# A change to a kernel

A Trainium2 kernel in raw Bass. Each change is traced through the code before it is run; then its result is given, and at the end why.

## The inputs

The reference program's inputs, by name, type and shape:

~~~text
x: float32 [1250, 768]
src: int32 [41250]
dst: int32 [41250]
L0_gnn_Wsrc: float32 [2, 768, 768]
L0_gnn_bsrc: float32 [2, 768]
L0_gnn_Wdst: float32 [2, 768, 768]
L0_gnn_bdst: float32 [2, 768]
L0_gnn_attn: float32 [2, 8, 96]
L0_gnn_ln_w: float32 [2, 768]
L0_gnn_ln_b: float32 [2, 768]
L0_gnn_on_w: float32 [768]
L0_gnn_on_b: float32 [768]
L0_mix_W_qkv: float32 [768, 2304]
L0_mix_b_qkv: float32 [2304]
L0_mix_W_out: float32 [768, 768]
L0_mix_b_out: float32 [768]
L0_ffn_in_weight: float32 [384, 768]
L0_ffn_in_bias: float32 [384]
L0_ffn_out_weight: float32 [384, 768]
~~~

## The kernel

This version passes the check below. Parts that the changes do not touch are left out, as marked.

~~~python
from contextlib import ExitStack, contextmanager
import concourse.bass as bass
from concourse import mybir
F32, BF16, I32 = mybir.dt.float32, mybir.dt.bfloat16, mybir.dt.int32
ALU, ACT, AX = mybir.AluOpType, mybir.ActivationFunctionType, mybir.AxisListType
P = 128
N, D, E = 1250, 768, 41250
LAYERS, H = 2, 8
HD = D // H
NT = -(-N // P)
FULL = N // P
LAST = N - FULL * P
KC = D // P
HALF = D // 2
HK = P // H
HW = HD + 1
QUAD = 4
HX = HD + QUAD
TX = H * HX
HM = 4
HH = H // HM
# ... lines 22 to 25 left out
S = 32
QS = P // S
QS_BITS = 2
NS = NT * QS
# ... lines 30 to 36 left out
BANK = 512
FAR = 1e30
TINY = 1e-30
SLOPE = 0.2
# ... lines 41 to 49 left out
class Link:
    def __init__(self, engine, sem, at=0):
        self.engine, self.sem, self.at = engine, sem, at
    def __call__(self, instruction):
        self.at = self.at + 1
        instruction.then_inc(self.sem, 1)
        self.engine.wait_ge(self.sem, self.at)
def allocator(nc, ctx):
    def sb(name, shape, dtype=F32):
        return ctx.enter_context(nc.sbuf_tensor(name, shape, dtype))
    return sb
# ... lines 61 to 63 left out
        sems = [ctx.enter_context(nc.semaphore(name)) for name in names]
# ... lines 65 to 67 left out
            def _(sp):
                for s in sems:
                    sp.sem_clear(s)
def rows_of(ap, t):
    return ap[:, bass.ds(t, 1), :].rearrange("p o d -> p (o d)")
# ... lines 73 to 77 left out
    def __init__(self, sb, name, sems, count=NT):
        self.count = count
        self.stats = sb(name + "_stats", [P, 2 * count, 6])
        self.mean = sb(name + "_mean", [P, count])
        self.dev = sb(name + "_dev", [P, count, 4])
        self.var = sb(name + "_var", [P, count])
        self.rstd = sb(name + "_rstd", [P, count])
        self.work = sb(name + "_work", [P, count])
        self.stats_done, self.order, self.applied = sems
    @classmethod
    def names(cls, name):
        return [f"{name}_{s}" for s in cls.SIGNALS]
    def vector(self, dve, data, gain=None, offset=None):
        with dve.Fori(0, NT) as t:
            for half in range(2):
                dve.bn_stats(rows_of(self.stats, t * 2 + half),
                             rows_of(data[:, :, half * HALF:(half + 1) * HALF], t)).then_inc(self.stats_done, 1)
        dve.wait_ge(self.stats_done, 2 * NT)
        self.scales(Link(dve, self.order))
        self.apply(dve, data, gain, offset)
# ... lines 98 to 100 left out
        means, spreads = groups[:, :, :, 1], groups[:, :, :, 2]
# ... lines 102 to 111 left out
        for _ in range(ROOT_STEPS):
# ... lines 113 to 130 left out
def sort_edges(src, dst, nc, iota_p, src_pad, dst_pad, unsorted, src_raw, dst_raw, **_):
    C = RAW // ME
    with nc.If(nc.values_load(unsorted[0:1, 0:1], min_val=0, max_val=E) > 0):
        with ExitStack() as ctx:
# ... lines 135 to 144 left out
            ps = ctx.enter_context(nc.psum_tensor("so_ps", [P, G], F32))
# ... lines 146 to 186 left out
                def _(act):
                    with act.Fori(0, C) as c:
                        act.wait_ge(placed, c + 1)
                        act.wait_ge(place_seen, c + 1)
                        act.activation(place[:], ps[:], ACT.Copy).then_inc(place_ready, 1)
# ... lines 192 to 235 left out
        at = j * NM
# ... lines 237 to 246 left out
        ident=sb("ident", [P, P]),
# ... lines 248 to 250 left out
        nodes=sb("nodes", [P, NT, D]),
# ... lines 252 to 271 left out
        x_mix=dram("x_mix", [P, NT * D]),
    )
def by_head(ap):
    return ap.rearrange("p (g h r) -> p h g r", h=H, r=QUAD)
# ... lines 276 to 280 left out
JOINED, ALONE = ((0, 1), (2, 3)), (4, 5)
# ... lines 282 to 285 left out
def places_of(nc, engine, places, m, macros, count=NS):
# ... lines 287 to 296 left out
def attend(layer, sums, table, attn, local_rows, global_rows, run_flags, src_index, dst_local, first_dst, still_first, block_of, sum_of,
           iota_row, node_of, ident, head_mask, head_rows, quarter_mask, dst_rows, sems, nc, **_):
    with ExitStack() as ctx:
        def sb(name, shape, dtype=F32):
            return ctx.enter_context(nc.sbuf_tensor(f"{name}_{layer}", shape, dtype))
        def psum(name):
            return ctx.enter_context(nc.psum_tensor(f"{name}_{layer}", [P, BANK], F32))
# ... lines 304 to 316 left out
        spread = sb("at_spread", [P, G, H, S])
# ... lines 318 to 320 left out
        scaled = [spread[:].rearrange("p j h d -> p (j h d)")[:, k * HW:(k + 1) * HW] for k in range(HH)]
        turned = [psum(f"at_turned{c}") for c in range(BANKS)]
        heads = psum("at_heads")
        back = psum("at_back")
        total = [psum(f"at_total{b}") for b in range(2)]
# ... lines 326 to 333 left out
        def part(j):
            return total[j // 2][:, j % 2 * HH * HX:(j % 2 + 1) * HH * HX].rearrange("p (k d) -> p k d", k=HH)
        with nc.Block() as block:
# ... lines 337 to 389 left out
                def bend(m, b, c, first=False):
                    if not first:
                        act.wait_ge(heads_done, m)
                    act.wait_ge(turned_done, m * KC + (c + 1))
                    act.activation(relu[c][:], turned[chunk(b, c)][:], ACT.Relu, scale=attn_size[:, c:c + 1]).then_inc(bent, 1)
# ... lines 395 to 516 left out
            def _(dve):
# ... lines 518 to 623 left out
                step(dve.tensor_tensor(apart[:], known[:], first_max[:], ALU.subtract))
# ... lines 625 to 627 left out
                dve.wait_ge(added, NM * ADDS + ADDS)
                at = places_of(nc, mybir.EngineType.DVE, block_of, 0, 1)
                for j in range(1, G):
                    spare = sums[:, NS + j - 1, :].rearrange("p (k d) -> p k d", k=HH)
                    into = sums[:, bass.ds(at[j], 1), :].rearrange("p o (k d) -> p (o k) d", k=HH)
                    for k in range(HH):
                        dve.tensor_scalar(scaled[k], spare[:, k], merge[:, j, 0, k:k + 1], None, ALU.mult).then_inc(firsts, 1)
                    dve.wait_ge(firsts, step.at + HH)
                    for k in range(HH):
# ... lines 637 to 706 stand in the diff
def load_and_mix(x, src, dst, W_qkv, b_qkv, nodes_t, kv, wq, q_bias, wq_loaded, q_bias_loaded, nc, nodes, ident, iota_p, node_of, iota_row,
                 row_valid, head_mask, head_rows, quarter_mask, src_pad, dst_pad, unsorted, **_):
    with ExitStack() as ctx:
        sb = allocator(nc, ctx)
        w = [sb(f"mx_w{s}", [P, KC, D]) for s in range(2)]
# ... lines 712 to 714 left out
        head_of = sb("mx_head_of", [P, HM])
        zeros = sb("mx_zeros", [1, ME], I32)
        here_i, next_i = sb("mx_here_i", [EP, ER], I32), sb("mx_next_i", [EP, ER], I32)
        here, after, falls = sb("mx_here", [EP, ER]), sb("mx_after", [EP, ER]), sb("mx_falls", [EP, ER])
        count, ones = sb("mx_count", [EP, 1]), sb("mx_ones", [EP, P])
        shift = sb("mx_shift", [P, NT])
        turned = ctx.enter_context(nc.psum_tensor("mx_turned", [P, 2 * BANK], F32))
        key_ps = ctx.enter_context(nc.psum_tensor("mx_key_ps", [P, 2, BANK], F32))
        value_ps = ctx.enter_context(nc.psum_tensor("mx_value_ps", [P, 2, BANK], F32))
        kv_ps = ctx.enter_context(nc.psum_tensor("mx_kv_ps", [P, 2, BANK], F32))
# ... lines 725 to 733 left out
        norms = [Norm(sb, f"mx_norm{g}", (stats_done, order, None), n) for g, (_, n) in enumerate(PARTS)]
        with nc.Block() as block:
            @block.sync
            def _(sp):
                def load_x(g):
                    first, last = PARTS[g][0], min(sum(PARTS[g]), FULL)
# ... lines 740 to 773 left out
                def normalize(g):
                    first, n = PARTS[g]
                    act.wait_ge(scaled, g + 1)
                    for t in range(first, first + n):
                        act.activation(nodes[:, t, :], nodes[:, t, :], ACT.Identity, bias=shift[:, t:t + 1],
                                       scale=norms[g].rstd[:, t - first:t - first + 1]).then_inc(node_ready, 1)
                def copy_turned(t):
                    act.wait_ge(turned_done, t + 1)
                    act.activation(nodes_t[:, :, t * P:(t + 1) * P], turned[:, 0:D].rearrange("p (c n) -> p c n", c=KC), ACT.Copy).then_inc(turned_copied, 1)
# ... lines 783 to 805 left out
                def turn(t):
                    pe.wait_ge(node_ready, t + 1)
                    if t:
                        pe.wait_ge(turned_copied, t)
                    for c in range(KC):
                        last = pe.transpose(turned[:, c * P:(c + 1) * P], nodes[:, t, c * P:(c + 1) * P], ident[:])
                    last.then_inc(turned_done, 1)
# ... lines 813 to 925 left out
def mix_queries(W_qkv, nodes_t, kv, mixed_t, wq, q_bias, wq_loaded, q_bias_loaded, out_loads, nc, **_):
    with ExitStack() as ctx:
        sb = allocator(nc, ctx)
# ... lines 929 to 931 left out
        q_ps, num_ps, den_ps = ([ctx.enter_context(nc.psum_tensor(f"mx_{s}_ps{b}", [P, BANK], F32)) for b in range(2)]
                                for s in ("q", "num", "den"))
        zeroed, pair_ready, q_done, q_low, q_exp, q_ready, weighed, q_taken, out_taken, order = ctx.enter_context(signals(nc, ["mx2_" + s for s in (
            "zeroed", "pair_ready", "q_done", "q_low", "q_exp", "q_ready", "weighed", "q_taken", "out_taken", "order")]))
# ... lines 936 to 939 left out
            def _(sp):
                for f in range(2, PAIRS):
                    sp.wait_ge(q_done, (f - 1) * CH)
                    sp.dma_start(wq[f % 2][:], W_qkv[:, f * P:(f + 1) * P].rearrange("(c p) n -> p c n", p=P)).then_inc(wq_loaded[f % 2], 16)
                    if f == 2:
                        for to, what, loaded in out_loads:
                            sp.dma_start(to, what).then_inc(loaded, 16)
# ... lines 947 to 969 left out
            def _(act):
                for k in range(STEPS):
                    size = CUTS[k % CH][1]
                    act.wait_ge(q_low, k + 1)
                    act.activation(low[k % 2][:, 0:size], low[k % 2][:, 0:size], ACT.Exp).then_inc(q_exp, 1)
# ... lines 975 to 1009 left out
def mix_out_and_index(x, dst, w_out, out_bias, offset, out_loaded, mixed_t, total, x_mix, nc, ident, iota_p, node_of, iota_row, src_index,
                      dst_local, first_dst, still_first, block_of, sum_of, src_pad, dst_pad, local_rows, global_rows, run_flags, block_list, **_):
    with ExitStack() as ctx:
        sb = allocator(nc, ctx)
        part = [sb(f"mx_part{b}", [P, KC, P]) for b in range(2)]
        before = sb("ix_before", [1, 1])
        dst_i, dst_f, junk = sb("ix_dst_i", [EP, ER], I32), sb("ix_dst_f", [EP, ER]), sb("ix_junk", [EP, ER])
        count, ones = sb("ix_count", [EP, NS]), sb("ix_ones", [EP, P])
        start = sb("ix_start", [P, NS + 1])
        first = sb("ix_first", [P, NS + 1])
# ... lines 1020 to 1023 left out
        blk, blk_i, shift = sb("ix_blk", [P, COLS]), sb("ix_blk_i", [P, COLS], I32), sb("ix_shift", [P, COLS])
# ... lines 1025 to 1031 left out
        row, same, near, diff = (sb("ix_" + s, [1, NM, G]) for s in ("row", "same", "near", "diff"))
        spare = sb("ix_spare", [1, G])
        runs = sb("ix_runs", [P, COLS, 2, P], BF16)
        ps = ctx.enter_context(nc.psum_tensor("ix_ps", [P, 3, BANK], F32))
        out_ps = [ctx.enter_context(nc.psum_tensor(f"mx_out_ps{b}", [P, 2, BANK], F32)) for b in range(2)]
        part_ready, done, added, summed_up, kept, zeroed = ctx.enter_context(signals(nc, ["mx3_" + s for s in (
            "part_ready", "done", "added", "summed_up", "kept", "zeroed")]))
# ... lines 1039 to 1072 left out
            def _(pool):
                pool.memset(before[:], -2.0).then_inc(before_made, 1)
                pool.wait_ge(base_made, 1)
                for c in range(COLS):
                    for k, pad in enumerate((src_pad, dst_pad)):
                        pool.indirect_dma_start(rows_i[:, c, k, :], None, pad.rearrange("(e o) -> e o", o=1),
                                                bass.IndirectOffsetOnAxis(base_i[:, c:c + 1], 0)).then_inc(gathered, 16)
# ... lines 1080 to 1255 left out
def mix(x, src, dst, W_qkv, b_qkv, W_out, b_out, on_b, k):
    nc = k["nc"]
    with ExitStack() as ctx:
        sb = allocator(nc, ctx)
# ... lines 1260 to 1266 left out
        w_out, out_bias, offset = sb("mx_wo", [P, KC, D]), sb("mx_bo", [P, D]), sb("mx_offset", [P, D])
# ... lines 1268 to 1271 left out
        total = nodes_t[:].rearrange("p c n -> p (c n)").rearrange("p (t d) -> p t d", t=NT)
        mix_out_and_index(x, dst, w_out, out_bias, offset, out_loaded, mixed_t, total, **k)
class RowNorm:
    def __init__(self, sb, name, count):
        self.count = count
        self.total, self.centre, self.spread, self.var, self.rstd, self.work = (
            sb(f"{name}_{s}", [P, count]) for s in ("total", "centre", "spread", "var", "rstd", "work"))
    def scales(self, step):
        dve = step.engine
        step(dve.tensor_scalar(self.var[:], self.spread[:], 1.0 / D, LN_EPS, ALU.mult, ALU.add))
        step(dve.tensor_scalar(self.work[:].bitcast(I32), self.var[:].bitcast(I32), 1, None, ALU.arith_shift_right))
        step(dve.tensor_scalar(self.rstd[:].bitcast(I32), self.work[:].bitcast(I32), -1.0, ROOT_SEED, ALU.mult, ALU.add))
        for _ in range(ROOT_STEPS):
            step(dve.tensor_tensor(self.work[:], self.rstd[:], self.rstd[:], ALU.mult))
# ... lines 1286 to 1299 stand in the diff
             "loaded", "moved", "order", "averaged", "below", "exp_done", "lifted", "settled", "centred", "squared", "shrunk", "finished"))
    def load(self, sp):
        sp.dma_start(self.gain[:], self.ln_w[self.layer:self.layer + 1, :].broadcast_to([P, D])).then_inc(self.loaded, 16)
        sp.dma_start(self.offset[:], self.ln_b[self.layer:self.layer + 1, :].broadcast_to([P, D])).then_inc(self.loaded, 16)
    def move(self, pe, t):
        if t:
            pe.wait_ge(self.averaged, t)
        for k in range(HH):
            for m in range(HM):
                for q in range(QS):
                    last = pe.matmul(self.moved_ps[q * S:(q + 1) * S, k, m * HW:(m + 1) * HW], self.ident[:, m * S:(m + 1) * S],
                                     self.sums[:, q * NT + t, k * HW:(k + 1) * HW], start=True, stop=True)
        last.then_inc(self.moved, 1)
    def heads(self, ap):
        return ap.rearrange("p (k m d) -> p k m d", k=HH, m=HM)
    def take(self, step, t):
# ... lines 1316 to 1319 left out
        inverse = self.inverse[:].rearrange("p (k m) -> p k m", k=HH)
        step(dve.tensor_scalar(inverse, self.moved_ps[:, :, HD:HM * HW:HW], TINY, None, ALU.max))
        step(dve.reciprocal(inverse, inverse))
        if t > 1:
            dve.wait_ge(self.below, t - 1)
            dve.wait_ge(self.lifted, t - 1)
        dve.tensor_tensor(self.heads(self.mean[t % 2][:]), self.moved_ps[:, :, 0:HM * HW].rearrange("p k (m d) -> p k m d", m=HM)[:, :, :, 0:HD],
                          inverse.unsqueeze(3).broadcast_to([P, HH, HM, HD]), ALU.mult).then_inc(self.averaged, 1)
    def bend(self, act, t):
        act.wait_ge(self.averaged, t + 1)
        if t > 1:
            act.wait_ge(self.settled, t - 1)
        act.activation(self.bent[t % 2][:], self.mean[t % 2][:], ACT.Relu, scale=-1.0).then_inc(self.below, 1)
        act.wait_ge(self.below, t + 1)
        act.activation(self.bent[t % 2][:], self.bent[t % 2][:], ACT.Exp, scale=-1.0).then_inc(self.exp_done, 1)
    def lift(self, dve, t):
# ... lines 1336 to 1342 stand in the diff
        norm, i = self.norm_of(t)
        dve.wait_ge(self.exp_done, t + 1)
        dve.wait_ge(self.lifted, t + 1)
        dve.scalar_tensor_tensor(self.nodes[:, t, :], self.bent[t % 2][:], -1.0, self.nodes[:, t, :], ALU.add, ALU.add,
                                 accum_out=norm.total[:, i:i + 1]).then_inc(self.settled, 1)
        dve.wait_ge(self.settled, t + 1)
        dve.tensor_scalar(norm.centre[:, i:i + 1], norm.total[:, i:i + 1], -1.0 / D, None, ALU.mult).then_inc(self.centred, 1)
    def square(self, act, t):
        norm, i = self.norm_of(t)
        act.wait_ge(self.centred, t + 1)
        if t:
            act.wait_ge(self.squared, t)
        act.activation(self.junk[:], self.nodes[:, t, :], ACT.Square, bias=norm.centre[:, i:i + 1], accum_out=norm.spread[:, i:i + 1]).then_inc(self.squared, 1)
    def shrink(self, dve, t):
        norm, i = self.norm_of(t)
        dve.scalar_tensor_tensor(self.nodes[:, t, :], self.nodes[:, t, :], norm.centre[:, i:i + 1], self.gain[:], ALU.add, ALU.mult).then_inc(self.shrunk, 1)
    def close(self, dve, t, total=None):
        norm, i = self.norm_of(t)
# ... lines 1361 to 1368 stand in the diff
            if t + 1 < first + n:
                self.take(step, t + 1)
            self.add(dve, t)
            if t + 1 < first + n:
# ... lines 1373 to 1382 stand in the diff
        self.norms[g].scales(step)
        self.shrink(dve, first)
# ... lines 1385 to 1391 stand in the diff
        name = f"pr{layer}"
        room = sums[:].rearrange("p s d -> p (s d)")[:, 0:KC * D]
        w_src, bias = sb(name + "_w_src", [P, KC, D])[:], [sb(f"{name}_b{s}", [P, D]) for s in range(2)]
        if layer:
            w_dst, kept = room.rearrange("p (c n) -> p c n", c=KC), None
            node_t = [sb(f"{name}_node_t{b}", [P, KC, P])[:] for b in range(2)]
        else:
            w_dst, kept = sb(name + "_w_dst", [P, KC, D])[:], sums[:].rearrange("p s d -> p (s d)")[:, 0:NT * D]
            node_t = [kept[:, t * D:(t + 1) * D].rearrange("p (c n) -> p c n", c=KC) for t in range(NT)]
        attn_lin, prod = sb(name + "_attn_lin", [P, D]), sb(name + "_prod", [P, D])
        src_row = [sb(f"{name}_src_row{b}", [P, TX]) for b in range(2)]
        dst_row = sb(name + "_dst_row", [P, D])
        parts = [sb(f"{name}_parts{b}", [P, SPLIT, D], BF16) for b in range(2)]
        turned = ctx.enter_context(nc.psum_tensor(name + "_turned", [P, 2 * BANK], F32))
        ps = [ctx.enter_context(nc.psum_tensor(f"{name}_ps{b}", [P, 2, BANK], F32)) for b in range(2)]
        moved_ps = ctx.enter_context(nc.psum_tensor(name + "_moved_ps", [P, 2, BANK], F32))
        (src_w_loaded, dst_w_loaded, attn_loaded, attn_ready, bias_loaded, turned_done, node_t_ready, product_done, product_taken, row_ready, order,
         split_ready, split_done, ones_made) = (nc.alloc_semaphore(f"{name}_{s}") for s in (
# ... lines 1410 to 1416 stand in the diff
        with nc.Block() as block:
            @block.gpsimd
            def _(pool):
                for signal in worn:
                    pool.sem_clear(signal)
            @block.sync
            def _(sp):
                def load_w(into, w, loaded):
                    sp.dma_start(into, w[layer].rearrange("(c p) n -> p c n", p=P)).then_inc(loaded, 16)
# ... lines 1426 to 1450 left out
                for b in range(2):
                    sp.wait_ge(row_stored[b], 16 * NT // 2)
                    sp.wait_ge(parts_moved[b], MOVES * NT // 2)
            @block.scalar
            def _(act):
                def copy_turned(i):
                    act.wait_ge(turned_done, i + 1)
                    if i >= len(node_t):
                        act.wait_ge(product_done, i - len(node_t) + 1)
                    act.activation(buffer(i), turned[:, 0:D].rearrange("p (c n) -> p c n", c=KC), ACT.Copy).then_inc(node_t_ready, 1)
                def split(t):
                    if t > 1:
                        act.wait_ge(parts_moved[t % 2], MOVES * (t // 2))
# ... lines 1464 to 1471 stand in the diff
                        for t in range(first, first + n):
                            if t + 1 < first + n:
                                settle.bend(act, t + 1)
                            settle.square(act, t)
# ... lines 1476 to 1486 stand in the diff
                    if settle and t + 1 < NT:
                        copy_turned(NT + t + 1)
                    split(t)
            @block.tensor
            def _(pe):
                def turn(i):
                    t = i % NT
                    if settle and i < NT:
                        pe.wait_ge(settle.finished, t + 1)
                    if i:
                        pe.wait_ge(node_t_ready, i)
                    for c in range(KC):
                        last = pe.transpose(turned[:, c * P:(c + 1) * P], nodes[:, t, c * P:(c + 1) * P], ident[:])
                    last.then_inc(turned_done, 1)
                def product(i, w, moving=None):
# ... lines 1502 to 1505 left out
                    for half in range(2):
                        if half and moving is not None:
                            settle.move(pe, moving)
                        for c in range(KC):
                            last = pe.matmul(ps[i % 2][:, half, 0:HALF], buffer(i)[:, c, :], w[:, c, half * HALF:(half + 1) * HALF],
# ... lines 1511 to 1529 left out
            def _(dve):
# ... lines 1531 to 1538 left out
                def source(t):
                    row = src_row[t % 2]
# ... lines 1541 to 1557 left out
                if settle:
                    settle.part(settling, 0)
                    dve.wait_ge(bias_loaded, 32)
                    dve.wait_ge(attn_ready, 1)
                    settle.part(settling, 1, {4: lambda: source(0), 5: lambda: source(1)})
                    source(2)
                    settle.part(settling, 2, {7: lambda: source(3), 8: lambda: source(4)})
                    for t in range(5, NT):
                        source(t)
                else:
                    dve.wait_ge(bias_loaded, 32)
                    dve.wait_ge(attn_ready, 1)
                    for t in range(NT):
# ... lines 1571 to 1577 stand in the diff
        y = sb("fi_y", [P, NT, D])
        w_in_rows = sb("fi_w_in_rows", [P, HC, D])
        w_in = sb("fi_w_in", [P, KC, HID])
# ... lines 1581 to 1610 stand in the diff
                    sp.dma_start(out[t * P:t * P + n, :], y[0:n, t, :]).then_inc(stored, 16)
# ... lines 1612 to 1623 stand in the diff
                        act.wait_ge(hidden_done, t - 1)
                    act.activation(node_t[t % 2][:], turned[:, 0:D].rearrange("p (c n) -> p c n", c=KC), ACT.Copy).then_inc(node_t_ready, 1)
                def gelu(t):
                    act.wait_ge(hidden_done, t + 1)
                    if t > 1:
# ... lines 1629 to 1650 stand in the diff
                    pe.wait_ge(node_ready, t + 1)
                    if t:
                        pe.wait_ge(node_t_ready, t)
                    for c in range(KC):
                        last = pe.transpose(turned[:, c * P:(c + 1) * P], nodes[:, t, c * P:(c + 1) * P], ident[:])
                    last.then_inc(turned_done, 1)
                def hide(t):
                    pe.wait_ge(node_t_ready, t + 1)
                    if t > 1:
                        pe.wait_ge(hidden_ready, HC * (t - 1))
                    for n in range(HC):
                        for c in range(KC):
                            last = pe.matmul(hidden_ps[t % 2][:, n * P:(n + 1) * P], w_in[:, c, n * P:(n + 1) * P], node_t[t % 2][:, c, :],
                                             start=c == 0, stop=c == KC - 1)
# ... lines 1665 to 1677 stand in the diff
                        pe.wait_ge(w_ready, c)
# ... lines 1679 to 1738 stand in the diff
    with ExitStack() as ctx:
        k = persistent(nc, allocator(nc, ctx))
        mix(x, src, dst, W_qkv, b_qkv, W_out, b_out, on_b, k)
        sums = allocator(nc, ctx)("sums", [P, NS + G - 1, HH * HW])
        sems = attend_signals(nc)
        with ExitStack() as inner:
            dst_rows = inner.enter_context(nc.sbuf_tensor("dst_rows", [SP_ROWS, NS, D], BF16, side="right"))
# ... lines 1746 to 1753 stand in the diff
        + ['L0_ffn_' + n for n in ('in_weight', 'in_bias', 'out_weight')])
def kernel(**inputs):
    import numpy as _np
    import concourse.bacc as _bacc
    from concourse import mybir as _mybir
# ... lines 1759 to 1769 left out
~~~

## The check

Each version is built for the chip and then run in the instruction-level simulator with its race detector on. The run must end, and the outputs must be finite and agree with the reference within bounds. A version can fail by a data race, a semaphore race, a deadlock, NaN or inf, wrong values, a read of memory that it has not written, or a refusal by the build. The simulator fills memory that was never written with NaN and refuses most reads of bytes that still belong to an earlier tile. The race detector takes semaphore waits and drains, with what follows from them, as order. Queue order serves between TensorE's matmuls and transposes, except in the row-tile case below; on another engine it does not order a compute instruction's write after an earlier compute instruction's read, whatever the distance. It also counts as data races, when nothing orders them, two engines on one PSUM bank and 32-partition quadrant, reads included; two matmuls from different row tiles of one tiling mode into one bank and quadrant; and two Pool instructions in which different Q7 cores both read or both write the same 16 partitions, the cores being counted from each operand's start partition. A wait on an engine's compute instruction covers its earlier compute instructions. Most reads of SBUF or PSUM bytes last written under another tensor's name are refused, padding included.

## Change 1, to the kernel above

~~~diff
--- before.py
+++ after.py
@@ -637,70 +637,6 @@
                         dve.scalar_tensor_tensor(into[:, k], into[:, k], merge[:, j, 1, k:k + 1], scaled[k], ALU.mult, ALU.add).then_inc(firsts, 1)
                     step.at += 2 * HH
                     dve.wait_ge(firsts, step.at)
-def end_layer(layer, sums, ln_w, ln_b, sems, nc, nodes, **_):
-    with ExitStack() as ctx:
-        sb = allocator(nc, ctx)
-        norm = Norm(sb, "norm1", [nc.alloc_semaphore(s) for s in Norm.names("norm1")])
-        gain, offset = sb("el_gain", [P, D]), sb("el_offset", [P, D])
-        bend = [sb(f"el_bend{b}", [P, NT // 2 * HH, HD]) for b in range(2)]
-        moved = sb("el_moved", [P, NT, D])
-        inverse = sb("el_inverse", [P, NS * HH])
-        loaded, order, mean_ready, below, exp_done, elu_done, first_moved, last_moved, added = names = [nc.alloc_semaphore("el_" + s) for s in (
-            "loaded", "order", "mean_ready", "below", "exp_done", "elu_done", "first_moved", "last_moved", "added")]
-        sems += [*names, norm.stats_done, norm.order, norm.applied]
-        UNITS, PART = 2 * QS, NT // 2
-        MOVES = HM * 16
-        heads = moved[:].rearrange("p t (g m d) -> p (t g) m d", g=HH, m=HM)
-        means = sums[:].rearrange("p s (g d) -> p (s g) d", g=HH)
-        def rows_at(u):
-            at = (u % QS * NT + u // QS * PART) * HH
-            return slice(at, at + PART * HH)
-        with nc.Block() as block:
-            @block.sync
-            def _(sp):
-                sp.dma_start(gain[:], ln_w[layer:layer + 1, :].broadcast_to([P, D])).then_inc(loaded, 16)
-                sp.dma_start(offset[:], ln_b[layer:layer + 1, :].broadcast_to([P, D])).then_inc(loaded, 16)
-                for u in range(UNITS):
-                    q, at = u % QS, u // QS * PART * HH
-                    sp.wait_ge(elu_done, u + 3)
-                    for m in range(HM):
-                        sp.dma_start(heads[q * S:(q + 1) * S, at:at + PART * HH, m, :],
-                                     means[m * S:(m + 1) * S, rows_at(u), 0:HD]).then_inc(first_moved if u < QS else last_moved, 16)
-            @block.scalar
-            def _(act):
-                for u in range(UNITS):
-                    act.wait_ge(mean_ready, u + 1)
-                    act.wait_ge(elu_done, u + 1)
-                    act.activation(bend[u % 2][:], means[:, rows_at(u), 0:HD], ACT.Relu, scale=-1.0).then_inc(below, 1)
-                    act.wait_ge(below, u + 1)
-                    act.activation(bend[u % 2][:], bend[u % 2][:], ACT.Exp, scale=-1.0).then_inc(exp_done, 1)
-            @block.vector
-            def _(dve):
-                step = Link(dve, order)
-                step(dve.tensor_scalar(inverse[:], means[:, 0:NS * HH, HD], TINY, None, ALU.max))
-                step(dve.reciprocal(inverse[:], inverse[:]))
-                def average(u):
-                    features = means[:, rows_at(u), 0:HD]
-                    dve.tensor_tensor(features, features, inverse[:, rows_at(u)].unsqueeze(2)
-                                      .broadcast_to([P, PART * HH, HD]), ALU.mult).then_inc(mean_ready, 1)
-                def elu(u):
-                    features = means[:, rows_at(u), 0:HD]
-                    dve.wait_ge(exp_done, u + 1)
-                    dve.scalar_tensor_tensor(features, features, 0.0, bend[u % 2][:], ALU.max, ALU.add).then_inc(elu_done, 1)
-                dve.sem_inc(elu_done, 2)
-                average(0)
-                average(1)
-                for u in range(UNITS):
-                    if u + 2 < UNITS:
-                        average(u + 2)
-                    elu(u)
-                for part, part_moved in enumerate((first_moved, last_moved)):
-                    dve.wait_ge(part_moved, QS * MOVES)
-                    with dve.Fori(part * PART, (part + 1) * PART) as t:
-                        dve.scalar_tensor_tensor(rows_of(nodes, t), rows_of(moved, t), -1.0, rows_of(nodes, t), ALU.add, ALU.add).then_inc(added, 1)
-                dve.wait_ge(loaded, 32)
-                dve.wait_ge(added, NT)
-                norm.vector(dve, nodes, gain, offset)
 PARTS = ((0, 3), (3, 3), (6, 4))
 W_KV = 2 * D
 CUTS = [(at, min(BANK, NT * P - at)) for at in range(0, NT * P, BANK)]
@@ -1286,14 +1222,15 @@
             step(dve.scalar_tensor_tensor(self.work[:], self.work[:], -0.5, self.var[:], ALU.mult, ALU.mult))
             step(dve.scalar_tensor_tensor(self.rstd[:], self.work[:], 1.5, self.rstd[:], ALU.add, ALU.mult))
 class Settle:
-    def __init__(self, nc, sb, psum, name, layer, sums, nodes, ident, ln_w, ln_b):
+    def __init__(self, nc, sb, psum, name, layer, sums, nodes, ident, ln_w, ln_b, parts):
+        self.parts = parts
         self.layer, self.sums, self.nodes, self.ident, self.ln_w, self.ln_b = layer, sums, nodes, ident, ln_w, ln_b
         self.gain, self.offset = sb(name + "_gain", [P, D]), sb(name + "_offset", [P, D])
         self.mean = [sb(f"{name}_mean{b}", [P, D]) for b in range(2)]
         self.bent = [sb(f"{name}_bent{b}", [P, D]) for b in range(2)]
         self.junk = sb(name + "_junk", [P, D])
         self.inverse = sb(name + "_inverse", [P, H])
-        self.norms = [RowNorm(sb, f"{name}_norm{g}", n) for g, (_, n) in enumerate(PARTS)]
+        self.norms = [RowNorm(sb, f"{name}_norm{g}", n) for g, (_, n) in enumerate(parts)]
         self.moved_ps = psum
         (self.loaded, self.moved, self.order, self.averaged, self.below, self.exp_done, self.lifted, self.settled, self.centred, self.squared,
          self.shrunk, self.finished) = (nc.alloc_semaphore(f"{name}_{s}") for s in (
@@ -1336,7 +1273,7 @@
         dve.wait_ge(self.averaged, t + 1)
         dve.scalar_tensor_tensor(self.nodes[:, t, :], self.mean[t % 2][:], 0.0, self.nodes[:, t, :], ALU.max, ALU.add).then_inc(self.lifted, 1)
     def norm_of(self, t):
-        for g, (first, n) in enumerate(PARTS):
+        for g, (first, n) in enumerate(self.parts):
             if first <= t < first + n:
                 return self.norms[g], t - first
     def add(self, dve, t):
@@ -1361,8 +1298,8 @@
         dve.wait_ge(self.shrunk, t + 1)
         dve.scalar_tensor_tensor(self.nodes[:, t, :], self.nodes[:, t, :], norm.rstd[:, i:i + 1], self.offset[:], ALU.mult, ALU.add,
                                  accum_out=total).then_inc(self.finished, 1)
-    def part(self, step, g, behind=None, totals=None):
-        dve, (first, n) = step.engine, PARTS[g]
+    def part(self, step, g, behind=None, closed=None, totals=None):
+        dve, (first, n) = step.engine, self.parts[g]
         self.take(step, first)
         self.lift(dve, first)
         for t in range(first, first + n):
@@ -1373,10 +1310,10 @@
                 self.lift(dve, t + 1)
             if behind and t in behind:
                 behind[t]()
-        self.normalize(step, g, totals)
-    def normalize(self, step, g, totals=None):
+        self.normalize(step, g, closed, totals)
+    def normalize(self, step, g, closed=None, totals=None):
         dve = step.engine
-        first, n = PARTS[g]
+        first, n = self.parts[g]
         if g == 0:
             dve.wait_ge(self.loaded, 32)
         dve.wait_ge(self.squared, first + n)
@@ -1385,7 +1322,11 @@
         for t in range(first, first + n):
             if t + 1 < first + n:
                 self.shrink(dve, t + 1)
-            self.close(dve, t, None if totals is None else totals[g][:, t - first:t - first + 1])
+            self.close(dve, t, None if totals is None else totals[:, t - first:t - first + 1])
+            if closed and t > first:
+                closed(t - 1)
+        if closed:
+            closed(first + n - 1)
 def turnover(layer, Wsrc, bsrc, Wdst, bdst, attn, ln_w, ln_b, sums, dst_rows, worn, nc, ident, nodes, table, **_):
     with ExitStack() as ctx:
         sb = allocator(nc, ctx)
@@ -1410,7 +1351,7 @@
              "src_w_loaded", "dst_w_loaded", "attn_loaded", "attn_ready", "bias_loaded", "turned_done", "node_t_ready", "product_done",
              "product_taken", "row_ready", "order", "split_ready", "split_done", "ones_made"))
         row_stored, parts_moved = ([nc.alloc_semaphore(f"{name}_{s}{b}") for b in range(2)] for s in ("row_stored", "parts_moved"))
-        settle = Settle(nc, sb, moved_ps, f"se{layer}", layer - 1, sums, nodes, ident, ln_w, ln_b) if layer else None
+        settle = Settle(nc, sb, moved_ps, f"se{layer}", layer - 1, sums, nodes, ident, ln_w, ln_b, PARTS) if layer else None
         MOVES = SPLIT * QS * 16
         def buffer(i):
             return node_t[i % len(node_t)]
@@ -1464,8 +1405,9 @@
                     for s in range(SPLIT):
                         act.wait_ge(split_ready, SPLIT * t + s + 1)
                         act.activation(parts[t % 2][:, s, :], dst_row[:], ACT.Copy).then_inc(split_done, 1)
-                act.wait_ge(attn_loaded, 16)
-                act.activation(by_head(attn_lin[:]), dst_row[:].rearrange("p (h g r) -> p h g r", h=H, r=QUAD), ACT.Copy, scale=SLOPE).then_inc(attn_ready, 1)
+                def scale_attn():
+                    act.wait_ge(attn_loaded, 16)
+                    act.activation(by_head(attn_lin[:]), dst_row[:].rearrange("p (h g r) -> p h g r", h=H, r=QUAD), ACT.Copy, scale=SLOPE).then_inc(attn_ready, 1)
                 if settle:
                     for g, (first, n) in enumerate(PARTS):
                         settle.bend(act, first)
@@ -1476,11 +1418,14 @@
                             if g and t == first:
                                 copy_turned(first - 1)
                         copy_turned(first)
+                        if g == 0:
+                            scale_attn()
                         if g < 2:
                             copy_turned(first + 1)
                     for t in range(PARTS[2][0] + 1, NT + 1):
                         copy_turned(t)
                 else:
+                    scale_attn()
                     for t in range(NT):
                         copy_turned(t)
                 for t in range(NT):
@@ -1571,7 +1516,8 @@
                         source(t)
                 for t in range(NT):
                     destination(t)
-def finish(on_w, in_weight, in_bias, out_weight, out, nc, ident, nodes, x_mix, **_):
+LAST_PARTS = ((0, 3), (3, 3), (6, 2), (8, 2))
+def finish(on_w, in_weight, in_bias, out_weight, out, ln_w, ln_b, sums, nc, ident, nodes, x_mix, **_):
     with ExitStack() as ctx:
         sb = allocator(nc, ctx)
         gain = sb("fi_gain", [P, D])
@@ -1581,30 +1527,42 @@
         w_out = sb("fi_w_out", [P, HC, D])
         bias = sb("fi_bias", [P, HC])
         shift = sb("fi_shift", [P, NT])
+        junk = [sb(f"fi_junk{b}", [P, D]) for b in range(2)]
         node_t = [sb(f"fi_node_t{b}", [P, KC, P]) for b in range(2)]
         hidden = [sb(f"fi_hidden{b}", [P, HC, P]) for b in range(2)]
         turned = ctx.enter_context(nc.psum_tensor("fi_turned", [P, 2 * BANK], F32))
         hidden_ps = [ctx.enter_context(nc.psum_tensor(f"fi_hidden_ps{b}", [P, BANK], F32)) for b in range(2)]
-        out_ps = [ctx.enter_context(nc.psum_tensor(f"fi_out_ps{b}", [P, 2, BANK], F32)) for b in range(2)]
-        (gain_loaded, w_in_loaded, w_out_loaded, w_turned, w_ready, stats_done, order, applied, scaled, node_ready, turned_done, node_t_ready,
-         hidden_done, hidden_ready, out_done, added, stored) = ctx.enter_context(signals(nc, ["fi_" + s for s in (
-             "gain_loaded", "w_in_loaded", "w_out_loaded", "w_turned", "w_ready", "stats_done", "order", "applied", "scaled", "node_ready",
-             "turned_done", "node_t_ready", "hidden_done", "hidden_ready", "out_done", "added", "stored")]))
-        y_loaded = ctx.enter_context(signals(nc, [f"fi_y_loaded{g}" for g in range(len(PARTS))]))
-        norm_h, norm_y = ([Norm(sb, f"fi_{name}{g}", (stats_done, order, applied), n) for g, (_, n) in enumerate(PARTS)] for name in "hy")
+        out_ps = ctx.enter_context(nc.psum_tensor("fi_out_ps", [P, 2, BANK], F32))
+        moved_ps = ctx.enter_context(nc.psum_tensor("fi_moved_ps", [P, 2, BANK], F32))
+        (gain_loaded, w_in_loaded, w_out_loaded, w_turned, w_ready, order, h_centred, h_squared, h_shrunk, summed_up, y_centred, y_squared, scaled,
+         node_ready, turned_done, node_t_ready, hidden_done, hidden_ready, out_done, added, stored) = ctx.enter_context(signals(nc, ["fi_" + s for s in (
+             "gain_loaded", "w_in_loaded", "w_out_loaded", "w_turned", "w_ready", "order", "h_centred", "h_squared", "h_shrunk", "summed_up",
+             "y_centred", "y_squared", "scaled", "node_ready", "turned_done", "node_t_ready", "hidden_done", "hidden_ready", "out_done", "added",
+             "stored")]))
+        y_loaded = ctx.enter_context(signals(nc, [f"fi_y_loaded{g}" for g in range(len(LAST_PARTS))]))
+        norm_h, norm_y = ([RowNorm(sb, f"fi_{name}{g}", n) for g, (_, n) in enumerate(LAST_PARTS)] for name in "hy")
+        settle = Settle(nc, sb, moved_ps, "se", LAYERS - 1, sums, nodes, ident, ln_w, ln_b, LAST_PARTS)
+        def part_of(t):
+            for g, (first, n) in enumerate(LAST_PARTS):
+                if first <= t < first + n:
+                    return g, t - first
+        def column(ap, t):
+            i = part_of(t)[1]
+            return ap[:, i:i + 1]
         with nc.Block() as block:
             @block.sync
             def _(sp):
                 def load_y(g):
-                    tiles = slice(PARTS[g][0], sum(PARTS[g]))
+                    tiles = slice(LAST_PARTS[g][0], sum(LAST_PARTS[g]))
                     sp.dma_start(y[:, tiles, :], x_mix.rearrange("p (t d) -> p t d", t=NT)[:, tiles, :]).then_inc(y_loaded[g], 16)
+                sp.dma_start(w_in_rows[:], in_weight.rearrange("(c p) n -> p c n", p=P)).then_inc(w_in_loaded, 16)
+                settle.load(sp)
                 sp.dma_start(gain[:], on_w.rearrange("(o n) -> o n", o=1).broadcast_to([P, D])).then_inc(gain_loaded, 16)
                 load_y(0)
-                sp.dma_start(w_in_rows[:], in_weight.rearrange("(c p) n -> p c n", p=P)).then_inc(w_in_loaded, 16)
-                load_y(1)
                 sp.dma_start(w_out[:], out_weight.rearrange("(c p) n -> p c n", p=P)).then_inc(w_out_loaded, 16)
                 sp.dma_start(bias[:], in_bias.rearrange("(c p) -> p c", p=P), allow_slow_non_contiguous=True).then_inc(w_out_loaded, 16)
-                load_y(2)
+                for g in range(1, len(LAST_PARTS)):
+                    load_y(g)
                 for t in range(NT):
                     n = P if t < FULL else LAST
                     sp.wait_ge(added, t + 1)
@@ -1612,12 +1570,24 @@
                 sp.wait_ge(stored, 16 * NT)
             @block.scalar
             def _(act):
-                def normalize(g):
-                    first, n = PARTS[g]
+                def square_h(t):
+                    g = part_of(t)[0]
+                    act.wait_ge(h_centred, t + 1)
+                    if t:
+                        act.wait_ge(h_squared, t)
+                    act.activation(junk[0][:], nodes[:, t, :], ACT.Square, bias=column(norm_h[g].centre, t),
+                                   accum_out=column(norm_h[g].spread, t)).then_inc(h_squared, 1)
+                def square_y(t):
+                    g = part_of(t)[0]
+                    act.wait_ge(y_centred, t + 1)
+                    if t:
+                        act.wait_ge(y_squared, t)
+                    act.activation(junk[1][:], y[:, t, :], ACT.Square, bias=column(norm_y[g].centre, t),
+                                   accum_out=column(norm_y[g].spread, t)).then_inc(y_squared, 1)
+                def normalize(t):
+                    g = part_of(t)[0]
                     act.wait_ge(scaled, g + 1)
-                    for t in range(first, first + n):
-                        act.activation(nodes[:, t, :], y[:, t, :], ACT.Identity, bias=shift[:, t:t + 1],
-                                       scale=norm_y[g].rstd[:, t - first:t - first + 1]).then_inc(node_ready, 1)
+                    act.activation(nodes[:, t, :], y[:, t, :], ACT.Identity, bias=shift[:, t:t + 1], scale=column(norm_y[g].rstd, t)).then_inc(node_ready, 1)
                 def copy_turned(t):
                     act.wait_ge(turned_done, t + 1)
                     if t > 1:
@@ -1629,22 +1599,45 @@
                         act.wait_ge(out_done, t - 1)
                     for c in range(HC):
                         act.activation(hidden[t % 2][:, c, :], hidden_ps[t % 2][:, c * P:(c + 1) * P], ACT.Gelu, bias=bias[:, c:c + 1]).then_inc(hidden_ready, 1)
+                settle.bend(act, 0)
+                settle.bend(act, 1)
+                settle.square(act, 0)
                 for c in range(HC):
                     act.wait_ge(w_turned, c + 1)
                     act.activation(w_in[:, :, c * P:(c + 1) * P], turned[:, 0:D].rearrange("p (c n) -> p c n", c=KC), ACT.Copy).then_inc(w_ready, 1)
-                normalize(0)
-                copy_turned(0)
-                copy_turned(1)
-                act.wait_ge(w_out_loaded, 32)
-                gelu(0)
-                for t in range(NT):
-                    for g in range(1, len(PARTS)):
-                        if t + 2 == PARTS[g][0]:
-                            normalize(g)
-                    if t + 2 < NT:
-                        copy_turned(t + 2)
-                    if t + 1 < NT:
-                        gelu(t + 1)
+                settle.bend(act, 2)
+                settle.square(act, 1)
+                settle.square(act, 2)
+                for g, (first, n) in enumerate(LAST_PARTS):
+                    for t in range(first, first + n):
+                        square_h(t)
+                    if g:
+                        gelu(first - 1)
+                    for t in range(first, first + n):
+                        square_y(t)
+                    for t in range(first, first + n):
+                        normalize(t)
+                    copy_turned(first)
+                    if g == 0:
+                        act.wait_ge(w_out_loaded, 32)
+                    if g + 1 < len(LAST_PARTS):
+                        after, more = LAST_PARTS[g + 1]
+                        settle.bend(act, after)
+                        copy_turned(first + 1)
+                        settle.bend(act, after + 1)
+                        settle.square(act, after)
+                        gelu(first)
+                        if more > 2:
+                            settle.bend(act, after + 2)
+                        for t in range(after + 1, after + more):
+                            settle.square(act, t)
+                        if n > 2:
+                            copy_turned(first + 2)
+                            gelu(first + 1)
+                    else:
+                        copy_turned(first + 1)
+                        gelu(first)
+                        gelu(first + 1)
             @block.tensor
             def _(pe):
                 def turn(t):
@@ -1665,13 +1658,15 @@
                     last.then_inc(hidden_done, 1)
                 def put_out(t):
                     pe.wait_ge(hidden_ready, HC * (t + 1))
-                    if t > 1:
-                        pe.wait_ge(added, t - 1)
+                    if t:
+                        pe.wait_ge(added, t)
                     for half in range(2):
                         for c in range(HC):
-                            last = pe.matmul(out_ps[t % 2][:, half, 0:HALF], hidden[t % 2][:, c, :], w_out[:, c, half * HALF:(half + 1) * HALF],
+                            last = pe.matmul(out_ps[:, half, 0:HALF], hidden[t % 2][:, c, :], w_out[:, c, half * HALF:(half + 1) * HALF],
                                              start=c == 0, stop=c == HC - 1)
                     last.then_inc(out_done, 1)
+                settle.move(pe, 0)
+                settle.move(pe, 1)
                 pe.wait_ge(w_in_loaded, 16)
                 for c in range(HC):
                     if c:
@@ -1679,60 +1674,80 @@
                     for n in range(KC):
                         last = pe.transpose(turned[:, n * P:(n + 1) * P], w_in_rows[:, c, n * P:(n + 1) * P], ident[:])
                     last.then_inc(w_turned, 1)
+                    if c == 0:
+                        settle.move(pe, 2)
+                settle.move(pe, 3)
                 pe.wait_ge(w_ready, HC)
-                turn(0)
-                turn(1)
-                hide(0)
-                pe.wait_ge(w_out_loaded, 32)
-                for t in range(NT):
-                    if t + 2 < NT:
-                        turn(t + 2)
-                    if t + 1 < NT:
-                        hide(t + 1)
-                    put_out(t)
+                for g, (first, n) in enumerate(LAST_PARTS):
+                    after = sum(LAST_PARTS[g])
+                    moves = min(LAST_PARTS[g + 1][1], NT - 1 - after) if after < NT else 0
+                    turn(first)
+                    if moves > 0:
+                        settle.move(pe, after + 1)
+                    turn(first + 1)
+                    hide(first)
+                    if moves > 1:
+                        settle.move(pe, after + 2)
+                    if g == 0:
+                        pe.wait_ge(w_out_loaded, 32)
+                    for t in range(first + 1, after):
+                        if t + 1 < after:
+                            turn(t + 1)
+                        hide(t)
+                        put_out(t - 1)
+                    if moves > 2:
+                        settle.move(pe, after + 3)
+                    put_out(after - 1)
             @block.vector
             def _(dve):
-                step, seen = Link(dve, order), Link(dve, stats_done)
-                def measure(norm, data, first):
-                    for t in range(norm.count):
-                        for half in range(2):
-                            dve.bn_stats(norm.stats[:, 2 * t + half, :], data[:, first + t, half * HALF:(half + 1) * HALF]).then_inc(stats_done, 1)
-                    seen.at += 2 * norm.count
-                    dve.wait_ge(stats_done, seen.at)
-                    norm.scales(step)
-                def sum_up(g):
-                    first, n = PARTS[g]
-                    if g == 0:
-                        dve.wait_ge(gain_loaded, 16)
-                    dve.wait_ge(y_loaded[g], 16)
-                    for t in range(n):
-                        dve.scalar_tensor_tensor(nodes[:, first + t, :], nodes[:, first + t, :], norm_h[g].mean[:, t:t + 1], gain[:],
-                                                 ALU.subtract, ALU.mult).then_inc(applied, 1)
-                    for t in range(n):
-                        dve.wait_ge(applied, 2 * first + t + 1)
-                        dve.scalar_tensor_tensor(y[:, first + t, :], nodes[:, first + t, :], norm_h[g].rstd[:, t:t + 1], y[:, first + t, :],
-                                                 ALU.mult, ALU.add).then_inc(applied, 1)
-                    dve.wait_ge(applied, 2 * (first + n))
-                def scale(g):
-                    first, n = PARTS[g]
-                    measure(norm_y[g], y, first)
-                    step(dve.scalar_tensor_tensor(shift[:, first:first + n], norm_y[g].mean[:], -1.0, norm_y[g].rstd[:], ALU.mult, ALU.mult))
-                    dve.sem_inc(scaled, 1)
+                step, settling = Link(dve, order), Link(dve, settle.order)
+                def centre_h(t):
+                    g = part_of(t)[0]
+                    dve.wait_ge(settle.finished, t + 1)
+                    dve.tensor_scalar(column(norm_h[g].centre, t), column(norm_h[g].total, t), -1.0 / D, None, ALU.mult).then_inc(h_centred, 1)
+                def centre_y(t):
+                    g = part_of(t)[0]
+                    dve.wait_ge(summed_up, t + 1)
+                    dve.tensor_scalar(column(norm_y[g].centre, t), column(norm_y[g].total, t), -1.0 / D, None, ALU.mult).then_inc(y_centred, 1)
+                def shrink_h(t):
+                    g = part_of(t)[0]
+                    dve.scalar_tensor_tensor(nodes[:, t, :], nodes[:, t, :], column(norm_h[g].centre, t), gain[:], ALU.add, ALU.mult).then_inc(h_shrunk, 1)
+                def sum_up(t):
+                    g = part_of(t)[0]
+                    dve.wait_ge(h_shrunk, t + 1)
+                    dve.scalar_tensor_tensor(y[:, t, :], nodes[:, t, :], column(norm_h[g].rstd, t), y[:, t, :], ALU.mult, ALU.add,
+                                             accum_out=column(norm_y[g].total, t)).then_inc(summed_up, 1)
                 def add(t):
                     dve.wait_ge(out_done, t + 1)
                     dve.wait_ge(node_ready, t + 1)
                     row = y[:, t, :].rearrange("p (s d) -> p s d", s=2)
-                    dve.tensor_tensor(row, out_ps[t % 2][:, :, 0:HALF], row, ALU.add).then_inc(added, 1)
-                for g in range(2):
-                    measure(norm_h[g], nodes, PARTS[g][0])
-                    sum_up(g)
-                    scale(g)
-                measure(norm_h[2], nodes, PARTS[2][0])
-                add(0)
-                sum_up(2)
-                add(1)
-                scale(2)
-                for t in range(2, NT):
+                    dve.tensor_tensor(row, out_ps[:, :, 0:HALF], row, ALU.add).then_inc(added, 1)
+                for g, (first, n) in enumerate(LAST_PARTS):
+                    after = first + n
+                    before = LAST_PARTS[g - 1][0] if g else 0
+                    settle.part(settling, g, closed=centre_h, totals=norm_h[g].total)
+                    if g:
+                        add(before)
+                    if g == 0:
+                        dve.wait_ge(gain_loaded, 16)
+                    dve.wait_ge(y_loaded[g], 16)
+                    dve.wait_ge(h_squared, after)
+                    norm_h[g].scales(step)
+                    shrink_h(first)
+                    for t in range(first, after):
+                        if t + 1 < after:
+                            shrink_h(t + 1)
+                        sum_up(t)
+                        if t > first:
+                            centre_y(t - 1)
+                    centre_y(after - 1)
+                    for t in range(before + 1, first):
+                        add(t)
+                    dve.wait_ge(y_squared, after)
+                    norm_y[g].scales(step)
+                    step(dve.tensor_tensor(shift[:, first:after], norm_y[g].centre[:], norm_y[g].rstd[:], ALU.mult))
+                    dve.sem_inc(scaled, 1)
+                for t in range(LAST_PARTS[-1][0], NT):
                     add(t)
 def program(nc, x, src, dst, Wsrc, bsrc, Wdst, bdst, attn, ln_w, ln_b, on_w, on_b, W_qkv, b_qkv, W_out, b_out,
             in_weight, in_bias, out_weight, out):
@@ -1746,8 +1761,7 @@
             for layer in range(LAYERS):
                 turnover(layer, Wsrc, bsrc, Wdst, bdst, attn, ln_w, ln_b, sums, dst_rows, worn=sems[0:-UNROLL] if layer else (), **k)
                 attend(layer, sums, attn=attn, dst_rows=dst_rows, sems=sems, **k)
-        end_layer(LAYERS - 1, sums, ln_w, ln_b, [], **k)
-        finish(on_w, in_weight, in_bias, out_weight, out, **k)
+        finish(on_w, in_weight, in_bias, out_weight, out, ln_w, ln_b, sums, **k)
 _INS = (['x', 'src', 'dst']
         + ['L0_gnn_' + n for n in ('Wsrc', 'bsrc', 'Wdst', 'bdst', 'attn', 'ln_w', 'ln_b', 'on_w', 'on_b')]
         + ['L0_mix_' + n for n in ('W_qkv', 'b_qkv', 'W_out', 'b_out')]
~~~

### Trace

**Step 1, inventory by hunk.**
- `end_layer` is deleted, with its twelve semaphores and the `moved` and `bend` buffers.
- `Settle` takes `parts`. `norm_of`, `part` and `normalize` use it, and gain `closed` and a per-group `totals`.
- `turnover` passes `PARTS`. The `attn_lin` activation becomes `scale_attn()` and moves later on ScalarE when `settle` exists.
- `finish` gains `LAST_PARTS`, `junk`, `RowNorm` groups, a `Settle` named "se" and a single `out_ps`. It adds `moved_ps`, new semaphores, and new DMA, ACT, PE and DVE orders.
- `program` drops the `end_layer` call and passes `sums`.

**Step 2, space.** PSUM in `finish`: `turned` 2 banks, `hidden_ps` 2, `out_ps` 2, `moved_ps` 2, so 8 of 8. For SBUF, HC is at most 4, because `hidden_ps` has 512 columns. Beyond `sums` and `nodes`: `y` 30720, three weight arrays at most 36864, `node_t` 6144, `hidden` 4096, `gain` 3072, `junk` 6144, Settle 7*3072 = 21504, about 108.5 KB. `turnover` with layer 1 holds `w_src` 18432, Settle 21504, `dst_rows` 40*768*2 = 61440, biases, `node_t`, `attn_lin`, `prod` and rows, about 129 KB before `parts`, over the same base. So `finish` is the smaller. Names: "se_" differs from "se1_", and "fi_h0_" from "fi_y0_".

**Step 3, `scale_attn`.** Can its later place block DVE? DVE runs `settle.part(settling, 0)` before `dve.wait_ge(attn_ready, 1)`. ACT reaches it after `copy_turned(0)`, which waits `turned_done` 1. `turn(0)` waits `settle.finished` 1, given by part 0. None of these needs `attn_ready`. The source `dst_row` is rewritten only by later work behind DVE's wait. Some SP and PE lines are left out, so they are not judged.

**Step 4, opening of `finish`.** PE: move 0, move 1 (`averaged` 1), transpose c=0, move 2 (`averaged` 2), the other c, move 3 (`averaged` 3). DVE: take0, lift0, take1, add0, lift1, take2, add1, lift2, add2. ACT: bend0, bend1, square0, w copies, bend2, square1, square2. add0 needs `exp_done` 1 from bend0; square0 needs `centred` 1 from add0; c=1 needs `w_ready` 1, after square0. bend2 needs `averaged` 3 and `settled` 1. DVE's `squared` 3 then arrives. No cycle.

**Step 5, group 0 into group 1.** `moves = min(3, 9-3)` = 3. PE: turn0, move4, turn1, hide0, move5, turn2, hide1, put_out0, hide2, put_out1, move6, put_out2. ACT after normalize: copy0, bend3, copy1, bend4, square3, gelu0, bend5, square4, square5, copy2, gelu1. DVE part 1: take3 has move3 already; take4 needs move4, which waits `averaged` 4 from take3. add3 needs bend3, just after copy0. take5 needs move5, behind hide0, whose `node_t_ready` 1 is copy0. add4 needs bend4, after copy1, hence turn1, hence move4. gelu0 needs hide0. bend5 needs `averaged` 6 and `settled` 4. Everything is fed.

DVE `add(0)` waits `out_done` 1: put_out0 follows hide1 (copy1) and gelu0. Does put_out1's `added` 1 trap move6? add0 comes before DVE needs move6. ACT's gelu2 in group 1 needs hide2 (copy2, `hidden_ready` HC) and `out_done` 1. add1 and add2 then release put_out2, which needs gelu2, placed before square_y.

**Step 6, middle and last groups.** Group 1: `moves = min(2, 9-6)` = 2. PE: turn3, move7, turn4, hide3, move8, turn5, hide4, put_out3, hide5, put_out4, put_out5. take6 uses move6 and take7 uses move7. move8 waits `averaged` 8 from take7, and its `hide3` predecessor needs copy3 and gelu1. ACT: copy3, bend6, copy4, bend7, square6, gelu3, square7, copy5, gelu4. gelu3 waits `out_done` 2; gelu4 waits 3; both come before group 2's part. gelu5 waits `out_done` 4: put_out3 needs `added` 3 and gelu3.

Group 2: `moves = min(2, 9-8)` = 1, so move9 follows turn6. All ten moves 0 to 9 are issued once, in order. take9 has move9. bend9 waits `averaged` 10. Group 3: `moves` 0. PE: turn8, turn9, hide8, hide9, put_out8, put_out9. gelu7 is issued in ACT's group 3, after hide7, with `out_done` 6. hide9 needs gelu7; put_out8 needs `added` 8, from add(7) in DVE's group 3. The last loop adds 8 and 9. The counts close.

**Step 7, PSUM hazards.** `out_ps` is now single: is it overwritten while DVE reads? `if t: pe.wait_ge(added, t)` closes it, and `out_done` orders the read. `moved_ps` is guarded by `averaged` t, raised by take's last read. `turned` is guarded by `w_ready` HC, then `node_t_ready` t. `hidden_ps[t%2]` needs `hidden_ready` HC*(t-1), covering gelu t-2. Moves use K=128 and differ only in column tile, so no row tiles mix. Every `moved_ps` column read lies in the 388 written per bank.

**Step 8, `nodes` and `y`.** `close` raises `finished`; `centre_h` waits t+1, then `h_centred`; `square_h` reads `nodes`; DVE waits `h_squared` after before `shrink_h` overwrites. `sum_up` waits `h_shrunk`, and `centre_y` waits `summed_up`. ACT's `normalize` overwrites `nodes` after `scaled`, which DVE raises after waiting for all `summed_up` and `y_squared`. `add` writes `y` after `node_ready` t+1, so after ACT's read. `y` arrives behind `y_loaded[g]`, `gain` behind `gain_loaded`, Settle's gain behind `loaded` 32. Junk rewrites wait `h_squared` t or `y_squared` t.

Double buffers: `mean` by `below` and `lifted` t-1, `bent` by `settled` t-1, `hidden` by `out_done` t-1, `node_t` by `hidden_done` t-1. The single `inverse` is rewritten on DVE after an earlier read. take's lines 1316 to 1319 are left out, so any wait on `moved` there is unseen; `finish` runs them unchanged.

**Step 9, values.** `centre` is -total/D; `spread` sums squares of x+centre; `scales` multiplies by 1/D and adds LN_EPS. `shift = centre*rstd` equals -mean*rstd, as ACT Identity needs. `totals[:, t - first:...]` matches the group arrays, and every column of total and spread is written before `scales`. `scaled` reaches g+1 per group. Division by the softmax sum, ELU with -1, residual and norm match the deleted block: `max(mean,0)` plus exp(-relu(-mean)) - 1. `sums` slot `q * NT + t` matches the old `q * NT` plus row indexing. `finish`'s block now follows `attend`'s block in the position that `end_layer`'s block had.

**Step 10, weighing.** No printed line leads to a fault. The riskiest new access is the single `out_ps`, closed by `pe.wait_ge(added, t)`. The riskiest schedule is the interleaved moves, bends and gelus, which step through without a cycle. What remains is unseen code and SBUF residue. The expectation is that the version passes.

Verdict before the run: it passes the check (chance of passing: 88 in 100).

### Result

The version passed the check. It also gave the right result on a Trainium2 chip.

## Why change 1 passed

A near version deadlocked:

~~~text
DeadlockException: Deadlock detected!
simulate(): machine quiescent with 40 timeline(s) still parked — deadlock:
  Core 0: DVE waits for PE, PE waits for DVE.
  The program has branches, so an instruction said to be still to come may never run.
  Core 0: DVE is stuck at I-14742 (EventSemaphore, just before kernel.py:1258): se_moved (Sem142) is 6 and must be >= 7. PE I-14108 (Matmult
~~~

From that version to this one:

~~~diff
--- before.py
+++ after.py
@@ -1681,10 +1681,11 @@
                 for g, (first, n) in enumerate(LAST_PARTS):
                     after = sum(LAST_PARTS[g])
+                    moves = min(LAST_PARTS[g + 1][1], NT - 1 - after) if after < NT else 0
                     turn(first)
-                    if after + 1 < NT:
+                    if moves > 0:
                         settle.move(pe, after + 1)
                     turn(first + 1)
                     hide(first)
-                    if after + 2 < NT:
+                    if moves > 1:
                         settle.move(pe, after + 2)
                     if g == 0:
@@ -1695,4 +1696,6 @@
                         hide(t)
                         put_out(t - 1)
+                    if moves > 2:
+                        settle.move(pe, after + 3)
                     put_out(after - 1)
             @block.vector
~~~

`LAST_PARTS` has groups of 3, 3, 2 and 2 tiles, and every `settle.move` must be issued once and in order. Four precede the group loop (0 to 3). Group 0 has `after` = 3 and `moves = min(3, 9 - 3)` = 3, so it issues 4, 5 and, under `if moves > 2`, `settle.move(pe, after + 3)`, which is move 6. Group 1 has `moves` = 2 (7 and 8), group 2 has 1 (9), and group 3 none: ten in all.

The near version had only `after + 1` and `after + 2`. It issued 4 and 5 in group 0, then 7 in group 1, so move 6 was never issued. `se_moved` stopped at 6, from moves 0 to 5. DVE's part 2 begins with `take(6)`, whose wait is the message's "is 6 and must be >= 7". PE's `move(7)` runs `pe.wait_ge(self.averaged, t)` with t = 7, and only `take(6)` gives the seventh `averaged`. The PE instruction is cut off in the message, so this is the likely other half of "PE waits for DVE".

The deciding rule comes from the code: each tile's take needs its own earlier move. The message confirms the count, since the wait on `moved` in `take` is left out of the print.

The trace in hindsight. The forecast was right. Steps 5 and 6 decided it: `moves` of 3, 2 and 1, "take6 uses move6", and ten moves in order.

Step 5 is false in "add1 and add2 then release put_out2". `put_out(2)` waits `added` 2, which is add 0 and add 1; `add(2)` itself waits `out_done` 3 from `put_out(2)`. Read literally, the false words would be a cycle.

Step 8 rested on left-out lines in `take` for the wait on `moved`; the near run's message shows it. Step 8 also left the rewrite of `inverse` without a closing line. `lift` supplies one between two takes: `dve.wait_ge(self.averaged, t + 1)`. The pass agrees. The pass also settles the SBUF residue doubt of step 10.

To carry over. When producer work is issued ahead across groups of unequal size, list every issued index group by group and check that each index the consumer waits for appears once, in order, before the consumer's group needs it.
